# A change to a kernel

A Trainium2 kernel in Tile. Each change is traced through the code before it is run; then its result is given, and at the end why.

## The inputs

The reference program's inputs, by name, type and shape:

~~~text
L0_attn_x: float32 [16, 256, 128]
L0_attn_ln_g: float32 [128]
L0_attn_ln_b: float32 [128]
L0_attn_w_qkv: float32 [1024, 128]
L0_attn_w_out: float32 [128, 512]
L0_ffn_router_w: float32 [128, 8]
L0_ffn_router_b: float32 [8]
L0_ffn_sw1: float32 [128, 256]
L0_ffn_sb1: float32 [256]
L0_ffn_sw2: float32 [256, 128]
L0_ffn_sb2: float32 [128]
L0_ffn_rw1: float32 [8, 128, 256]
L0_ffn_rb1: float32 [8, 256]
L0_ffn_rw2: float32 [8, 256, 128]
L0_ffn_rb2: float32 [8, 128]
L1_attn_ln_w: float32 [128]
L1_attn_ln_b: float32 [128]
L1_attn_uv_w: float32 [640, 128]
L1_attn_uv_b: float32 [640]
L1_attn_gamma: float32 [2, 128]
L1_attn_beta: float32 [2, 128]
L1_attn_w: float32 [127]
L1_attn_o_w: float32 [128, 256]
L1_attn_o_b: float32 [128]
L1_ffn_gate_w: float32 [32, 128]
L1_ffn_gate_bias: float32 [32]
L1_ffn_expert_gate: float32 [32, 64, 128]
L1_ffn_expert_up: float32 [32, 64, 128]
L1_ffn_expert_down: float32 [32, 128, 64]
L1_ffn_shared_gate: float32 [128, 128]
L1_ffn_shared_up: float32 [128, 128]
L1_ffn_shared_down: float32 [128, 128]
~~~

## The kernel

This version passes the check below.

~~~python
import math
from contextlib import ExitStack
import numpy as np
import concourse.bass as bass
import concourse.tile as tile
from concourse import mybir
from concourse.masks import make_identity
from concourse._compat import with_exitstack
F32 = mybir.dt.float32
I32 = mybir.dt.int32
U32 = mybir.dt.uint32
AF = mybir.ActivationFunctionType
ALU = mybir.AluOpType
AX = mybir.AxisListType
PSUM = bass.MemoryType.PSUM
P = 128
B, N, D = 16, 256, 128
T = B * N
G = 512
NG = T // G
NC = G // P
HEADS, DH = 8, 64
E0, H0 = 8, 256
E1, I1 = 32, 64
NGRP = 4
GE = E1 // NGRP
RT = 256
NT0 = 2 * T // RT + E0 - 1
W0 = 2 * H0 + 2
EPS = 1e-5
NEG = -3.4028234663852886e38
TAKEN = -(2.0 ** 127)
ROUTED = 2.5
VEC = {}
for _n, _k in (("ln_g", 1), ("ln_b", 1), ("sb1", 2), ("sb2", 1), ("ln_w1", 1), ("ln_b1", 1),
               ("ub", 2), ("bb", 1), ("bsb", 1), ("g", 2), ("gs", 2), ("be", 2), ("bes", 2), ("ob", 1)):
    VEC[_n] = (sum(k for _, k in VEC.values()), _k)
NVEC = sum(k for _, k in VEC.values())
@with_exitstack
def two_layers(ctx: ExitStack, tc: tile.TileContext, a: dict, out: bass.AP):
    nc = tc.nc
    x_d = a["x"]
    const = ctx.enter_context(tc.tile_pool(name="const", bufs=1))
    keep = ctx.enter_context(tc.tile_pool(name="keep", bufs=NG))
    small = ctx.enter_context(tc.tile_pool(name="small", bufs=4))
    ps = ctx.enter_context(tc.tile_pool(name="ps", bufs=1, space=PSUM))
    rows = ctx.enter_context(tc.tile_pool(name="rows", bufs=2, space=bass.MemoryType.DRAM))
    banks = {"s": 2, "t": 2, "o": 1, "mm": 3}
    turn = [["mm"], 0]
    def bank(tag, name):
        return ps.tile([P, G], F32, tag=tag, name=name, bufs=banks[tag])
    def mm_tile(name):
        tags, n = turn
        turn[1] += 1
        return bank(tags[n % len(tags)], name)
    def acc_tile(name):
        return bank("t", name)
    def load(name, shape, src=None, eng=None, pool=const):
        t = pool.tile(shape, F32, tag=name, name=name)
        (eng or nc.scalar).dma_start(out=t, in_=a[name] if src is None else src)
        return t
    xs = []
    for g in range(NG):
        xg = const.tile([P, NC, D], F32, tag=f"x{g}", name=f"x{g}")
        xs.append(xg)
    x_r = x_d.rearrange("(g c p) d -> g p c d", p=P, c=NC)
    nc.sync.dma_start(out=xs[0], in_=x_r[0])
    vec = load("vec", [P, NVEC])
    first = ExitStack()
    w_a = first.enter_context(tc.tile_pool(name="w_a", bufs=1))
    wv = load("wv", [P, 512], pool=w_a)
    wqk = load("wqk", [P, 512], pool=w_a)
    wqks = load("wqks", [P, 512], pool=w_a)
    cosq = load("cosq", [P, N], pool=w_a, eng=nc.sync)
    sinq = load("sinq", [P, N], pool=w_a, eng=nc.sync)
    cosk = load("cosk", [P, N], pool=w_a, eng=nc.sync)
    sink = load("sink", [P, N], pool=w_a, eng=nc.sync)
    mask = load("mask", [P, 2, N], pool=w_a, eng=nc.sync)
    wo = load("wo", [P, 4, D], pool=w_a)
    rtw = load("rtw", [P, E0])
    rtb = load("rtb", [P, NC, E0], src=a["rtb"].partition_broadcast(P))
    tie0 = load("tie0", [P, E0 * E0], src=a["tie0"].partition_broadcast(P))
    for g in range(1, NG):
        nc.sync.dma_start(out=xs[g], in_=x_r[g])
    upper = load("upper", [P, P])
    steps = load("steps", [P, T // RT], src=a["steps"].partition_broadcast(P))
    tiles = load("tiles", [P, NT0], src=a["tiles"].partition_broadcast(P))
    sw1 = load("sw1", [P, H0])
    sw2 = load("sw2", [P, 2, D])
    rb2 = load("rb2", [E0, D])
    gtw = load("gtw", [P, E1])
    gtb = load("gtb", [P, NC, E1], src=a["gtb"].partition_broadcast(P))
    tieg = load("tieg", [P, NGRP * NGRP], src=a["tieg"].partition_broadcast(P))
    def col(name, i=0):
        at = VEC[name][0] + i
        return vec[:, at : at + 1]
    ident = const.tile([P, P], F32, tag="ident", name="ident")
    make_identity(nc, ident)
    mhalf = const.tile([P, NC], F32, tag="mhalf", name="mhalf")
    nc.gpsimd.memset(mhalf, -0.5)
    ones = const.tile([P, P], F32, tag="ones", name="ones")
    nc.gpsimd.memset(ones, 1.0)
    xn_all = w_a.tile([P, NG * NC, D], F32, tag="xn_all", name="xn_all")
    r2_all = const.tile([P, NG, NC], F32, tag="r2_all", name="r2_all")
    rk_all = const.tile([P, NG * NC, E0], F32, tag="rk_all", name="rk_all")
    pr_all = const.tile([P, NG * NC, E0], F32, tag="pr_all", name="pr_all")
    w0_all = const.tile([P, NG * NC, E0], F32, tag="w0_all", name="w0_all")
    slot_w = const.tile([P, 2, NG * NC], F32, tag="slot_w", name="slot_w")
    slot_at = const.tile([P, 2, NG * NC], U32, tag="slot_at", name="slot_at")
    tile_off = const.tile([P, NT0], I32, tag="tile_off", name="tile_off")
    x_rows = rows.tile([NT0 * RT, D], F32, tag="x_rows", name="x_rows", bufs=1)
    y_rows = rows.tile([NT0 * RT, D], F32, tag="y_rows", name="y_rows", bufs=1)
    def normalise(dst, src, name):
        st = small.tile([P, NC, 6], F32, tag="bst", name=f"bst_{name}")
        mv = small.tile([P, NC, 2], F32, tag="bmv", name=f"bmv_{name}")
        for c in range(NC):
            nc.vector.bn_stats(out=st[:, c, :], in_=src[:, c, :])
        for c in range(NC):
            nc.vector.bn_aggr(out=mv[:, c, :], in_=st[:, c, :])
        ve = small.tile([P, NC], F32, tag="bve", name=f"bve_{name}")
        nc.vector.tensor_scalar(ve, mv[:, :, 1], EPS, None, ALU.add)
        rs = small.tile([P, NC], F32, tag="brs", name=f"brs_{name}")
        nc.gpsimd.tensor_tensor(rs, ve, mhalf, ALU.pow)
        for c in range(NC):
            nc.vector.tensor_scalar(
                dst[:, c, :], src[:, c, :], mv[:, c, 0:1], rs[:, c : c + 1], ALU.subtract, ALU.mult
            )
        return mv[:, :, 1], rs
    def again(r2, var, rs, name):
        ve = small.tile([P, NC], F32, tag="bve2", name=f"bve2_{name}")
        nc.vector.tensor_tensor(ve, rs, rs, ALU.mult)
        nc.vector.tensor_tensor(ve, ve, var, ALU.mult)
        nc.vector.tensor_scalar(ve, ve, EPS, None, ALU.add)
        nc.gpsimd.tensor_tensor(r2, ve, mhalf, ALU.pow)
    def scaled(dst, src, r2):
        for c in range(NC):
            nc.vector.tensor_scalar(dst[:, c, :], src[:, c, :], r2[:, c : c + 1], None, ALU.mult)
    def transposed(src, name):
        t = mm_tile(name)
        for c in range(NC):
            nc.tensor.transpose(t[:, c * P : (c + 1) * P], src[:, c, :], ident)
        return t
    def weights_transposed(w, n, pool, name):
        t = mm_tile(f"{name}_ps")
        for c in range(NC):
            nc.tensor.transpose(t[:n, c * P : (c + 1) * P], w[:, c, :], ident)
        s = pool.tile([n, G], F32, tag=name, name=name)
        nc.vector.tensor_copy(s, t[:n, :])
        return s
    def stored(wT, n, name):
        d = rows.tile([n, G], F32, tag=f"rows{n}", name=f"rows_{name}")
        nc.sync.dma_start(out=d, in_=wT)
        return d
    def before(rank, v, tie, n, name):
        v_o = v.unsqueeze(2).to_broadcast([P, NC, n, n])
        v_i = v.unsqueeze(3).to_broadcast([P, NC, n, n])
        gt = small.tile([P, NC, n, n], F32, tag=f"gt{n}", name=f"gt_{name}", bufs=2)
        eq = small.tile([P, NC, n, n], F32, tag=f"eq{n}", name=f"eq_{name}", bufs=2)
        nc.vector.tensor_tensor(gt, v_o, v_i, ALU.is_gt)
        nc.vector.tensor_tensor(eq, v_o, v_i, ALU.is_equal)
        nc.vector.tensor_tensor(
            eq.rearrange("p c i j -> p c (i j)"),
            eq.rearrange("p c i j -> p c (i j)"),
            tie.unsqueeze(1).to_broadcast([P, NC, n * n]),
            ALU.mult,
        )
        nc.vector.tensor_tensor(gt, gt, eq, ALU.add)
        nc.vector.tensor_reduce(rank, gt, AX.X, ALU.add)
    def route0(g, xnT):
        ps_r = mm_tile(f"rt_{g}")
        ps_r = ps_r[:, : NC * E0].rearrange("p (c e) -> p c e", e=E0)
        for c in range(NC):
            nc.tensor.matmul(ps_r[:, c, :], xnT[:, c * P : (c + 1) * P], rtw, start=True, stop=True)
        yield
        lg = small.tile([P, NC, E0], F32, tag="lg", name=f"lg_{g}")
        nc.vector.tensor_tensor(lg, ps_r, rtb, ALU.add)
        mx = small.tile([P, NC], F32, tag="rmx", name=f"rmx_{g}")
        nc.vector.tensor_reduce(mx, lg, AX.X, ALU.max)
        nc.vector.tensor_tensor(lg, lg, mx.unsqueeze(2).to_broadcast([P, NC, E0]), ALU.subtract)
        pr = pr_all[:, g * NC : (g + 1) * NC, :]
        nc.scalar.activation(pr, lg, AF.Exp)
        yield
        sm = small.tile([P, NC], F32, tag="rsm", name=f"rsm_{g}")
        nc.vector.tensor_reduce(sm, pr, AX.X, ALU.add)
        nc.vector.reciprocal(sm, sm)
        nc.vector.tensor_tensor(pr, pr, sm.unsqueeze(2).to_broadcast([P, NC, E0]), ALU.mult)
        before(rk_all[:, g * NC : (g + 1) * NC, :], pr, tie0, E0, f"r0_{g}")
        yield
    scattered = []
    def places0(wk):
        nch = NG * NC
        fl = lambda t: t.rearrange("p n e -> p (n e)")
        top, sel = (wk.tile([P, nch, E0], F32, tag=f"m{i}", name=f"m{i}", bufs=1) for i in range(2))
        nc.vector.tensor_scalar(fl(sel), fl(rk_all), 2.0, None, ALU.is_lt)
        nc.vector.tensor_scalar(fl(top), fl(rk_all), 0.0, None, ALU.is_equal)
        nc.vector.tensor_tensor(fl(w0_all), fl(sel), fl(pr_all), ALU.mult)
        acc = sel
        for i in range(5):
            k = 1 << i
            nxt = wk.tile([P, nch, E0], F32, tag=f"cum{i % 2}", name=f"cum{i}", bufs=1)
            nc.vector.tensor_copy(nxt[:, :k, :], acc[:, :k, :])
            nc.vector.tensor_tensor(nxt[:, k:, :], acc[:, k:, :], acc[:, : nch - k, :], ALU.add)
            acc = nxt
        ex = wk.tile([P, nch, E0], F32, tag="ex", name="ex", bufs=1)
        nc.vector.tensor_tensor(ex, acc, sel, ALU.subtract)
        pos_ps = mm_tile("pos_ps")[:, : nch * E0]
        nc.tensor.matmul(pos_ps, upper, fl(sel), start=True, stop=False)
        nc.tensor.matmul(pos_ps, ones, fl(ex), start=False, stop=True)
        cnt = mm_tile("cnt_ps")[:, :E0]
        nc.tensor.matmul(cnt, ones, acc[:, nch - 1, :], start=True, stop=True)
        ns = T // RT
        full = wk.tile([P, E0, ns], F32, tag="full", name="full", bufs=1)
        nc.vector.tensor_tensor(
            full, cnt.unsqueeze(2).to_broadcast([P, E0, ns]), steps.unsqueeze(1).to_broadcast([P, E0, ns]), ALU.is_gt
        )
        used = wk.tile([P, E0], F32, tag="used", name="used", bufs=1)
        nc.vector.tensor_reduce(used, full, AX.X, ALU.add)
        low = wk.tile([P, E0, E0], F32, tag="low", name="low", bufs=1)
        nc.vector.tensor_tensor(
            low, used.unsqueeze(1).to_broadcast([P, E0, E0]), tie0.rearrange("p (i j) -> p i j", j=E0), ALU.mult
        )
        begin = wk.tile([P, E0], F32, tag="begin", name="begin", bufs=1)
        nc.vector.tensor_reduce(begin, low, AX.X, ALU.add)
        row0 = wk.tile([P, E0], F32, tag="row0", name="row0", bufs=1)
        nc.vector.tensor_scalar(row0, begin, float(RT), None, ALU.mult)
        pos = wk.tile([P, nch, E0], F32, tag="pos", name="pos", bufs=1)
        nc.vector.tensor_tensor(
            pos, pos_ps.rearrange("p (n e) -> p n e", e=E0), row0.unsqueeze(1).to_broadcast([P, nch, E0]), ALU.add
        )
        nc.vector.tensor_tensor(fl(sel), fl(sel), fl(top), ALU.subtract)
        for s, m in enumerate((top, sel)):
            at = wk.tile([P, nch, E0], F32, tag="at", name=f"at{s}", bufs=1)
            nc.vector.tensor_tensor(at, m, pos, ALU.mult)
            atr = wk.tile([P, nch], F32, tag="atr", name=f"atr{s}", bufs=1)
            nc.vector.tensor_reduce(atr, at, AX.X, ALU.add)
            nc.vector.tensor_copy(slot_at[:, s, :], atr)
        for s, m in enumerate((top, sel)):
            nc.vector.tensor_tensor(m, m, pr_all, ALU.mult)
            nc.vector.tensor_reduce(slot_w[:, s, :], m, AX.X, ALU.add)
        le = wk.tile([P, NT0, E0], F32, tag="le", name="le", bufs=1)
        nc.vector.tensor_tensor(
            le, begin.unsqueeze(1).to_broadcast([P, NT0, E0]), tiles.unsqueeze(2).to_broadcast([P, NT0, E0]), ALU.is_le
        )
        ex_t = wk.tile([P, NT0], F32, tag="ex_t", name="ex_t", bufs=1)
        nc.vector.tensor_reduce(ex_t, le, AX.X, ALU.add)
        nc.vector.tensor_scalar(ex_t, ex_t, -1.0, None, ALU.add)
        off = wk.tile([P, NT0], F32, tag="off", name="off", bufs=1)
        nc.vector.tensor_scalar(off, ex_t, float(P), None, ALU.mult)
        nc.vector.tensor_copy(tile_off, off)
    def scatter0(n):
        for s in range(2):
            ins = nc.gpsimd.indirect_dma_start(
                out=x_rows, out_offset=bass.IndirectOffsetOnAxis(ap=slot_at[:, s, n : n + 1], axis=0),
                in_=xn_all[:, n, :], in_offset=None, bounds_check=NT0 * RT - 1, oob_is_err=True,
            )
            if scattered:
                tc.declare_no_dep(ins.ins, group="places", reason="no two of them write the same row")
            tc.add_to_no_dep_group("places", ins.ins)
            scattered.append(ins)
    yTs, xnTs = [], []
    with first as pa:
        wk = pa.enter_context(tc.tile_pool(name="wkA", bufs=2))
        def routed(g):
            xn = xn_all[:, g * NC : (g + 1) * NC, :]
            again(r2_all[:, g, :], *normalise(xn, xs[g], f"a{g}"), f"b{g}")
            yield
            t = transposed(xn, f"xnT_{g}")
            xnT = keep.tile([P, G], F32, tag="xnT", name=f"xnTs_{g}")
            nc.scalar.copy(xnT, t)
            xnTs.append(xnT)
            yield
            yield from route0(g, xnT)
        xhTs0, vs, oTs, heads = {}, {}, {}, {}
        def prepare(g):
            xh = wk.tile([P, NC, D], F32, tag="xh", name=f"xh_{g}")
            scaled(xh, xn_all[:, g * NC : (g + 1) * NC, :], r2_all[:, g, :])
            yield
            t = transposed(xh, f"xhT_{g}")
            xhT = wk.tile([P, G], F32, tag="xhT", name=f"xhTs_{g}")
            nc.scalar.activation(xhT, t, AF.Identity, bias=col("ln_b"), scale=col("ln_g"))
            xhTs0[g] = xhT
            vs[g] = wk.tile([P, NC, 512], F32, tag="v", name=f"v_{g}")
            yield
        def values(g, c):
            pv = mm_tile(f"pv_{g}_{c}")
            nc.tensor.matmul(pv, xhTs0[g][:, c * P : (c + 1) * P], wv, start=True, stop=True)
            later.append(lambda: nc.scalar.copy(vs[g][:, c, :], pv))
        def over(t):
            return t.unsqueeze(1).to_broadcast([P, 2, N])
        later, turning = [], []
        def rotated(n):
            g, hp = divmod(n, 4)
            h = slice(hp * P, (hp + 1) * P)
            pq = mm_tile(f"pq_{g}_{hp}")
            nc.tensor.matmul(pq, wqk[:, h], xhTs0[g], start=True, stop=True)
            pw = mm_tile(f"pw_{g}_{hp}")
            nc.tensor.matmul(pw, wqks[:, h], xhTs0[g], start=True, stop=True)
            heads[n] = got = []
            def half(what, cs, sn, eng):
                r = wk.tile([P, 2, N], F32, tag=f"rot{what}", name=f"{what}_{g}_{hp}", bufs=3)
                s = wk.tile([P, 2, N], F32, tag="rots", name=f"s{what}_{g}_{hp}", bufs=3)
                nc.vector.tensor_tensor(r, pq.rearrange("p (b n) -> p b n", n=N), over(cs), ALU.mult)
                nc.vector.tensor_tensor(s, pw.rearrange("p (b n) -> p b n", n=N), over(sn), ALU.mult)
                eng.tensor_tensor(r, r, s, ALU.add)
                got.append(r)
            turning.extend((
                lambda: half("q", cosq, sinq, nc.gpsimd), lambda: half("k", cosk, sink, nc.vector)
            ))
        def scores(s):
            q, k = heads[s // 2]
            b = s % 2
            pr = wk.tile([P, 2, 2, N], F32, tag="pr", name=f"p_{s}", bufs=3)
            mx = small.tile([P, 4], F32, tag="amx", name=f"mx_{s}")
            nm = small.tile([P, 4], F32, tag="anm", name=f"nm_{s}")
            sp = [bank("s", f"s_{s}_{h}").rearrange("p (i j) -> p i j", j=N) for h in range(2)]
            for i in range(2):
                for h in range(2):
                    rows = slice(h * DH, (h + 1) * DH)
                    nc.tensor.matmul(
                        sp[h][:, i, :], q[rows, b, i * P : (i + 1) * P], k[rows, b, :], start=True, stop=True
                    )
            for h in range(2):
                for i in range(2):
                    nc.vector.tensor_tensor_reduce(
                        out=pr[:, h, i, :], in0=sp[h][:, i, :], in1=mask[:, i, :], scale=1.0, scalar=NEG,
                        op0=ALU.add, op1=ALU.max, accum_out=mx[:, 2 * h + i : 2 * h + i + 1],
                    )
                nc.vector.tensor_scalar(nm[:, 2 * h : 2 * h + 2], mx[:, 2 * h : 2 * h + 2], -1.0, None, ALU.mult)
            return pr, nm
        def exponentials(s, pr, nm):
            sm = small.tile([P, 4], F32, tag="asm", name=f"sm_{s}")
            for n in range(4):
                row = pr[:, n // 2, n % 2, :]
                nc.scalar.activation(
                    row, row, AF.Exp, bias=nm[:, n : n + 1], scale=1.0, accum_out=sm[:, n : n + 1]
                )
            return sm
        def divided(s, pr, sm):
            nc.vector.reciprocal(sm, sm)
            for n in range(4):
                row = pr[:, n // 2, n % 2, :]
                nc.vector.tensor_scalar(row, row, sm[:, n : n + 1], None, ALU.mult)
        def turned0(s, pr):
            tps = []
            for h in range(2):
                tp = bank("t", f"t_{s}_{h}")
                for j in range(2):
                    for i in range(2):
                        at = j * N + i * P
                        nc.tensor.transpose(tp[:, at : at + P], pr[:, h, i, j * P : (j + 1) * P], ident)
                tps.append(tp)
            return tps
        def evicted(s, tps):
            pT = wk.tile([P, 2, 2, N], F32, tag="pT", name=f"pT_{s}")
            for h in range(2):
                nc.scalar.copy(pT[:, h].rearrange("p j i -> p (j i)"), tps[h])
            return pT
        def attended(s, pT):
            g, (hp, b) = s // 8, divmod(s % 8, 2)
            if s % 8 == 0:
                oTs[g] = wk.tile([P, 4, G], F32, tag="oT", name=f"oT_{g}")
            op = bank("o", f"o_{s}")[:, :N]
            for j in range(2):
                for h in range(2):
                    nc.tensor.matmul(
                        op[h * DH : (h + 1) * DH, :],
                        vs[g][:, 2 * b + j, (2 * hp + h) * DH : (2 * hp + h + 1) * DH],
                        pT[:, h, j, :], start=(j == 0), stop=(j == 1),
                    )
            nc.scalar.copy(oTs[g][:, hp, b * N : (b + 1) * N], op)
        def project(g):
            oT = oTs.pop(g)
            yp = mm_tile(f"y0_{g}")
            for hp in range(4):
                nc.tensor.matmul(yp, wo[:, hp, :], oT[:, hp, :], start=(hp == 0), stop=(hp == 3))
            yT = keep.tile([P, G], F32, tag="yT", name=f"yT_{g}")
            nc.scalar.activation(yT, yp, AF.Identity, bias=col("sb2"))
            yTs.append(yT)
        NS = NG * 8
        sc, pTs, sms = {}, {}, {}
        order = mybir.EngineType
        with tc.manual_schedule(engines={order.PE, order.DVE, order.Activation, order.Pool}):
            routing = {g: routed(g) for g in range(NG)}
            preparing = {g: prepare(g) for g in range(NG)}
            def step(gens, g, n=1):
                if 0 <= g < NG:
                    for _ in range(n):
                        next(gens[g], None)
            step(routing, 0)
            step(preparing, 0, 2)
            rotated(0)
            for f in turning:
                f()
            turning.clear()
            step(routing, 0, 2)
            step(routing, 1)
            step(preparing, 1)
            for c in range(NC):
                values(0, c)
            for f in later:
                f()
            later.clear()
            step(routing, 0, 2)
            step(routing, 1)
            rotated(1)
            for s in range(-2, NS + 1):
                g, r = divmod(s, 8)
                if 0 <= s < NS:
                    tps = turned0(s, sc.pop(s)[0])
                if 0 <= s + 1 < NS:
                    sms[s + 1] = exponentials(s + 1, *sc[s + 1])
                if 0 <= s < NS:
                    pTs[s] = evicted(s, tps)
                for f in later:
                    f()
                later.clear()
                for f in turning:
                    f()
                turning.clear()
                if s < 0:
                    step(routing, 1, 2)
                else:
                    step(routing, 2 * g + 2 + r // 4, (1, 1, 1, 2)[r % 4])
                if r == 0:
                    step(preparing, g + 1)
                if s >= 0 and r == 6:
                    step(preparing, g + 2)
                if 0 <= s + 1 < NS:
                    divided(s + 1, sc[s + 1][0], sms.pop(s + 1))
                if s + 2 < NS:
                    sc[s + 2] = scores(s + 2)
                if s >= 1:
                    attended(s - 1, pTs.pop(s - 1))
                if s % 2 and 2 <= (s + 5) // 2 < NS // 2:
                    rotated((s + 5) // 2)
                if s < 0:
                    continue
                if r == 2 and g:
                    project(g - 1)
                if r in (4, 6) and g + 1 < NG:
                    values(g + 1, r - 4)
                    values(g + 1, r - 3)
                if s == 10:
                    zero = w_a.tile([P, 2 * D], F32, tag="zero", name="zero")
                    nc.gpsimd.memset(zero, 0.0)
                    x_r0 = x_rows.rearrange("(t p c) d -> p t (c d)", p=P, c=2)
                    nc.sync.dma_start(out=x_r0, in_=zero.unsqueeze(1).to_broadcast([P, NT0, 2 * D]))
                if s == 26:
                    places0(wk)
                if 27 <= s < 59:
                    scatter0(s - 27)
            project(NG - 1)
    turn[0] = ["mm", "s", "mm", "o", "mm", "s"]
    late = ctx.enter_context(tc.tile_pool(name="late", bufs=1))
    spread = ctx.enter_context(tc.tile_pool(name="spread", bufs=4))
    uvu = load("uvu", [P, 256], pool=late, eng=nc.sync)
    uvv = load("uvv", [P, 256], pool=late, eng=nc.sync)
    uvb = load("uvb", [P, P], pool=late, eng=nc.sync)
    uvs = load("uvs", [P, P], pool=late, eng=nc.sync)
    vb = load("vb", [P, 256], src=a["vb"].partition_broadcast(P), pool=late, eng=nc.sync)
    cosr = load("cosr", [P, N], pool=late, eng=nc.sync)
    sinr = load("sinr", [P, N], pool=late, eng=nc.sync)
    biasT = load("biasT", [P, 2, N], pool=late, eng=nc.sync)
    ow = load("ow", [P, 2, D], pool=late, eng=nc.sync)
    sg = load("sg", [P, P], pool=late, eng=nc.sync)
    su = load("su", [P, P], pool=late, eng=nc.sync)
    sd = load("sd", [P, D], pool=late, eng=nc.sync)
    with ExitStack() as pb:
        wk = pb.enter_context(tc.tile_pool(name="wkB", bufs=2))
        def shared0(g):
            wT = weights_transposed(w0_all[:, g * NC : (g + 1) * NC], E0, wk, "wT0")
            yp = acc_tile(f"y1_{g}")
            nc.tensor.matmul(yp, rb2, wT, start=True, stop=False)
            for c in range(2):
                hp = mm_tile(f"hs_{g}_{c}")
                nc.tensor.matmul(hp, sw1[:, c * P : (c + 1) * P], xnTs[g], start=True, stop=True)
                h = wk.tile([P, G], F32, tag="hs", name=f"hss_{g}_{c}", bufs=4)
                nc.scalar.activation(h, hp, AF.Gelu, bias=col("sb1", c))
                nc.tensor.matmul(yp, sw2[:, c, :], h, start=False, stop=(c == 1))
            nc.vector.tensor_tensor(yTs[g], yTs[g], yp, ALU.add)
        xr = x_rows.rearrange("(t c p) d -> t p c d", p=P, c=2)
        yr = y_rows.rearrange("(t c p) d -> t p c d", p=P, c=2)
        offs = {}
        def fetched(t):
            if t % 8 == 0:
                n = min(8, NT0 - t)
                got = nc.values_load_multi_w_load_instructions(
                    tile_off[0:1, t : t + n], engines=[mybir.EngineType.SP], min_val=0, max_val=(E0 - 1) * P,
                    skip_runtime_bounds_check_because="a count of comparisons, from 0 to 7, times 128",
                )[1]
                for i in range(n):
                    offs[t + i] = got[i]
            we = wk.tile([P, W0], F32, tag="we", name=f"we_{t}", bufs=6)
            nc.sync.dma_start(out=we, in_=a["ex0"][bass.ds(offs[t], P), :])
            xt = wk.tile([P, 2, D], F32, tag="xt", name=f"xt_{t}", bufs=6)
            ins = nc.sync.dma_start(out=xt, in_=xr[t])
            for sc in scattered:
                tc.add_manual_dep(
                    ins.ins, sc.ins.name, mybir.DependencyInfo(mybir.DependencyClass.Sync, mybir.DependencyReason.DATA),
                    reason="rows from all tokens",
                )
            return we, xt
        def turned(t, we, xt):
            tp = mm_tile(f"xtT_{t}")[:, :RT]
            for c in range(2):
                nc.tensor.transpose(tp[:, c * P : (c + 1) * P], xt[:, c, :], ident)
            xT = wk.tile([P, RT], F32, tag="xT", name=f"xT_{t}", bufs=4)
            nc.vector.tensor_copy(xT, tp)
            return we, xT
        def hidden(t, we, xT):
            hp = mm_tile(f"h0_{t}").rearrange("p (c t) -> p c t", t=RT)
            h = wk.tile([P, 2, RT], F32, tag="h", name=f"h0s_{t}", bufs=4)
            for c in range(2):
                nc.tensor.matmul(hp[:, c, :], we[:, c * P : (c + 1) * P], xT, start=True, stop=True)
            for c in range(2):
                at = 2 * H0 + c
                nc.scalar.activation(h[:, c, :], hp[:, c, :], AF.Gelu, bias=we[:, at : at + 1])
            return we, h
        def down(t, we, h):
            yp = mm_tile(f"yr_{t}")[:, : 2 * D].rearrange("p (c d) -> p c d", d=D)
            for ch in range(2):
                for c in range(2):
                    nc.tensor.matmul(
                        yp[:, ch, :], h[:, c, ch * P : (ch + 1) * P], we[:, H0 + c * D : H0 + (c + 1) * D],
                        start=(c == 0), stop=(c == 1),
                    )
            y = wk.tile([P, 2, D], F32, tag="yt", name=f"yt_{t}", bufs=4)
            nc.vector.tensor_copy(y, yp)
            nc.sync.dma_start(out=yr[t], in_=y)
        for g in range(NG):
            shared0(g)
        stage = [fetched, turned, hidden, down]
        at = [0, 4, 5, 6]
        state = {}
        for t in range(NT0 + at[-1]):
            for f, d in zip(stage, at):
                i = t - d
                if 0 <= i < NT0:
                    state[i] = f(i, *state.get(i, ()))
        eg = load("eg", [P, E1 // 2, P], pool=late, eng=nc.sync)
        eu = load("eu", [P, E1 // 2, P], pool=late, eng=nc.sync)
        ed = load("ed", [P, E1 // 2, D], pool=late, eng=nc.sync)
    with ExitStack() as pc:
        wk = pc.enter_context(tc.tile_pool(name="wkC", bufs=2))
        xn1Ts, xhTs, scs = {}, {}, {}
        def finish0(g):
            yg = wk.tile([P, NC * 2, D], F32, tag="yg", name=f"yg_{g}", bufs=1)
            for c in range(NC):
                for s in range(2):
                    nc.gpsimd.indirect_dma_start(
                        out=yg[:, 2 * c + s, :], out_offset=None, in_=y_rows,
                        in_offset=bass.IndirectOffsetOnAxis(
                            ap=slot_at[:, s, g * NC + c : g * NC + c + 1], axis=0
                        ),
                        bounds_check=NT0 * RT - 1, oob_is_err=True,
                    )
            yield
            t = transposed(yTs[g].rearrange("p (c t) -> p c t", t=P), f"yt_{g}")
            nc.vector.tensor_tensor(xs[g], xs[g], t.rearrange("p (c d) -> p c d", d=D), ALU.add)
            for c in range(NC):
                for s in range(2):
                    nc.vector.scalar_tensor_tensor(
                        xs[g][:, c, :], yg[:, 2 * c + s, :], slot_w[:, s, g * NC + c : g * NC + c + 1],
                        xs[g][:, c, :], ALU.mult, ALU.add,
                    )
            yield
            xn = wk.tile([P, NC, D], F32, tag="xn", name=f"xn1_{g}")
            r2 = small.tile([P, NC], F32, tag="brs2", name=f"brs2_{g}")
            again(r2, *normalise(xn, xs[g], f"c{g}"), f"d{g}")
            nc.gpsimd.tensor_tensor(xs[g], xs[g], xn, ALU.add)
            t = transposed(xn, f"xn1T_{g}")
            xnT = wk.tile([P, G], F32, tag="xn1T", name=f"xn1Ts_{g}")
            nc.scalar.copy(xnT, t)
            xn1Ts[g] = xnT
            yield
            xh = wk.tile([P, NC, D], F32, tag="xh", name=f"xh1_{g}")
            scaled(xh, xn, r2)
            t = transposed(xh, f"xh1T_{g}")
            xhT = wk.tile([P, G], F32, tag="xh1T", name=f"xh1Ts_{g}")
            nc.scalar.activation(xhT, t, AF.Identity, bias=col("ln_b1"), scale=col("ln_w1"))
            xhTs[g] = xhT
            yield
            gl = mm_tile(f"gl_{g}")
            for c in range(NC):
                nc.tensor.matmul(
                    gl[:, c * E1 : (c + 1) * E1], xnT[:, c * P : (c + 1) * P], gtw, start=True, stop=True
                )
            sc = wk.tile([P, NC, E1], F32, tag="sc", name=f"sc_{g}")
            nc.scalar.activation(sc.rearrange("p c e -> p (c e)"), gl[:, : NC * E1], AF.Sigmoid)
            scs[g] = sc
            yield
        def route1(g):
            sc = scs[g]
            ch = small.tile([P, NC, E1], F32, tag="ch", name=f"ch_{g}")
            nc.vector.tensor_tensor(ch, sc, gtb, ALU.add)
            t8 = small.tile([P, NC * NGRP, 8], F32, tag="t8", name=f"t8_{g}")
            chg = ch.rearrange("p c (q e) -> p (c q) e", e=GE)
            for n in range(NC * NGRP):
                nc.vector.max(out=t8[:, n, :], in_=chg[:, n, :])
            gs = small.tile([P, NC, NGRP], F32, tag="gsum", name=f"gs_{g}")
            nc.vector.tensor_tensor(gs.rearrange("p c q -> p (c q)"), t8[:, :, 0], t8[:, :, 1], ALU.add)
            rk = small.tile([P, NC, NGRP], F32, tag="grk", name=f"grk_{g}")
            before(rk, gs, tieg, NGRP, f"r1_{g}")
            nc.vector.tensor_scalar(rk, rk, 2.0, None, ALU.is_lt)
            nc.vector.tensor_tensor(
                chg, chg, rk.rearrange("p c q -> p (c q)").unsqueeze(2).to_broadcast([P, NC * NGRP, GE]), ALU.mult
            )
            nc.vector.tensor_scalar(ch, ch, 0.0, None, ALU.add)
            m8 = small.tile([P, NC, 8], F32, tag="m8", name=f"m8_{g}")
            rp = small.tile([P, NC, E1], F32, tag="rp", name=f"rp_{g}")
            for c in range(NC):
                nc.vector.max(out=m8[:, c, :], in_=ch[:, c, :])
            for c in range(NC):
                nc.vector.match_replace(
                    out=rp[:, c, :], in_to_replace=m8[:, c, :], in_values=ch[:, c, :], imm_value=TAKEN
                )
            w = small.tile([P, NC, E1], F32, tag="w1", name=f"w1_{g}")
            nc.vector.scalar_tensor_tensor(w, rp, TAKEN, sc, ALU.is_equal, ALU.mult)
            sm = small.tile([P, NC], F32, tag="wsm", name=f"wsm_{g}")
            nc.vector.tensor_reduce(sm, w, AX.X, ALU.add)
            nc.vector.tensor_scalar(sm, sm, 1e-20, None, ALU.add)
            nc.vector.reciprocal(sm, sm)
            nc.vector.tensor_tensor(w, w, sm.unsqueeze(2).to_broadcast([P, NC, E1]), ALU.mult)
            nc.vector.tensor_scalar(w, w, ROUTED, None, ALU.mult)
            d = stored(weights_transposed(w, E1, wk, "wT1"), E1, f"r1_{g}")
            got = []
            pairs = d.rearrange("(n two) t -> two n t", two=2)
            for q in range(E1 // 4):
                bc = spread.tile([P, 2, G], F32, tag="bc", name=f"bc1_{g}_{q}")
                for h in range(2):
                    nc.sync.dma_start(
                        out=bc[h * I1 : (h + 1) * I1],
                        in_=pairs[h, 2 * q : 2 * q + 2, :].partition_broadcast(I1),
                    )
                got.append(bc)
            return got
        def gau(g, zp):
            xhT = xhTs[g]
            u = wk.tile([P, 2, G], F32, tag="u", name=f"u_{g}", bufs=1)
            base = []
            for what, w, b in (("b", uvb, col("bb")), ("s", uvs, col("bsb"))):
                pb_ = mm_tile(f"pb{what}_{g}")
                nc.tensor.matmul(pb_, w, xhT, start=True, stop=True)
                t = wk.tile([P, G], F32, tag=f"base{what}", name=f"base{what}_{g}", bufs=1)
                nc.scalar.activation(t, pb_, AF.Silu, bias=b)
                base.append(t)
            v = wk.tile([P, NC, 256], F32, tag="v1", name=f"v1_{g}")
            for c2 in range(NC // 2):
                pv = mm_tile(f"pv1_{g}_{c2}").rearrange("p (c e) -> p c e", e=256)
                for c in range(2):
                    at = (2 * c2 + c) * P
                    nc.tensor.matmul(pv[:, c, :], xhT[:, at : at + P], uvv, start=True, stop=True)
                vv = v[:, 2 * c2 : 2 * c2 + 2, :]
                nc.vector.tensor_tensor(vv, pv, vb.unsqueeze(1).to_broadcast([P, 2, 256]), ALU.add)
                nc.scalar.activation(vv, vv, AF.Silu)
            for e in range(2):
                pu = mm_tile(f"pu_{g}_{e}")
                nc.tensor.matmul(pu, uvu[:, e * P : (e + 1) * P], xhT, start=True, stop=True)
                nc.scalar.activation(u[:, e, :], pu, AF.Silu, bias=col("ub", e))
            qk = []
            for n in range(2):
                r = wk.tile([P, 2, N], F32, tag=f"r1{n}", name=f"r1{n}_{g}")
                s = wk.tile([P, 2, N], F32, tag="r1s", name=f"r1s{n}_{g}")
                rf, sf = (t.rearrange("p b n -> p (b n)") for t in (r, s))
                nc.vector.tensor_scalar(rf, base[0], col("g", n), col("be", n), ALU.mult, ALU.add)
                nc.vector.tensor_scalar(sf, base[1], col("gs", n), col("bes", n), ALU.mult, ALU.add)
                nc.vector.tensor_tensor(r, r, cosr.unsqueeze(1).to_broadcast([P, 2, N]), ALU.mult)
                nc.gpsimd.tensor_tensor(s, s, sinr.unsqueeze(1).to_broadcast([P, 2, N]), ALU.mult)
                nc.gpsimd.tensor_tensor(r, r, s, ALU.add)
                qk.append(r)
            q, k = qk
            gated = wk.tile([P, 2, G], F32, tag="gated", name=f"gated_{g}")
            yield
            kerns = []
            for b in range(2):
                sp = mm_tile(f"s1_{g}_{b}")
                for j in range(2):
                    nc.tensor.matmul(
                        sp[:, j * N : (j + 1) * N], k[:, b, j * P : (j + 1) * P], q[:, b, :], start=True, stop=True
                    )
                kn = wk.tile([P, 2, N], F32, tag="kn", name=f"kn_{g}_{b}")
                kf = kn.rearrange("p j i -> p (j i)")
                nc.vector.scalar_tensor_tensor(
                    kf, sp, 1.0 / math.sqrt(128.0), biasT.rearrange("p j i -> p (j i)"), ALU.mult, ALU.add
                )
                nc.vector.scalar_tensor_tensor(kf, kf, 0.0, kf, ALU.max, ALU.mult)
                kerns.append(kn)
            yield
            for b in range(2):
                op = mm_tile(f"o1_{g}_{b}").rearrange("p (e i) -> p e i", i=N)
                for e in range(2):
                    for j in range(2):
                        nc.tensor.matmul(
                            op[:, e, :], v[:, 2 * b + j, e * P : (e + 1) * P], kerns[b][:, j, :],
                            start=(j == 0), stop=(j == 1),
                        )
                at = slice(b * N, (b + 1) * N)
                nc.vector.tensor_tensor(gated[:, :, at], op, u[:, :, at], ALU.mult)
            yield
            for e in range(2):
                nc.tensor.matmul(zp, ow[:, e, :], gated[:, e, :], start=False, stop=False)
            yield
        def finish1(g, zp):
            z = wk.tile([P, G], F32, tag="z", name=f"z_{g}", bufs=1)
            nc.scalar.activation(z, zp, AF.Identity, bias=col("ob"))
            t = transposed(z.rearrange("p (c t) -> p c t", t=P), f"zt_{g}")
            o = wk.tile([P, NC, D], F32, tag="o", name=f"out_{g}")
            nc.vector.tensor_tensor(o, xs[g], t.rearrange("p (c d) -> p c d", d=D), ALU.add)
            nc.sync.dma_start(out=out.rearrange("(g c p) d -> g p c d", p=P, c=NC)[g], in_=o)
        last = None
        for _ in finish0(0):
            pass
        wT = None
        for g in range(NG):
            xnT = xn1Ts[g]
            zp = acc_tile(f"z_{g}")
            queue = []
            attention = gau(g, zp)
            if g == 0:
                wT = route1(0)
                next(attention)
                next(attention)
            wT_next = None
            coming = finish0(g + 1) if g + 1 < NG else None
            for n in range(-1, E1 // 2):
                wg, wu, wd = (sg, su, sd) if n < 0 else (eg[:, n, :], eu[:, n, :], ed[:, n, :])
                gp = mm_tile(f"g1_{g}_{n}")
                nc.tensor.matmul(gp, wg, xnT, start=True, stop=True)
                up = mm_tile(f"u1_{g}_{n}")
                nc.tensor.matmul(up, wu, xnT, start=True, stop=True)
                h = wk.tile([P, G], F32, tag="h1", name=f"h1_{g}_{n}", bufs=4)
                nc.scalar.activation(h, gp, AF.Silu)
                nc.vector.tensor_tensor(h, h, up, ALU.mult)
                if n >= 0:
                    nc.vector.tensor_tensor(h, h, wT[n // 2][:, n % 2, :], ALU.mult)
                queue.append((wd, h))
                if len(queue) > 2:
                    w, r = queue.pop(0)
                    nc.tensor.matmul(zp, w, r, start=(n == 1), stop=False)
                if n == 0 and last is not None:
                    finish1(*last)
                if n in (2, 5, 8, 11) and not (g == 0 and n < 8):
                    next(attention)
                if n in (-1, 3, 4, 6, 7) and coming is not None:
                    next(coming)
                if n == 9 and g + 1 < NG:
                    wT_next = route1(g + 1)
            for w, r in queue:
                nc.tensor.matmul(zp, w, r, start=False, stop=(r is queue[-1][1]))
            wT = wT_next
            last = (g, zp)
        finish1(*last)
def _tables():
    f = np.float32
    c = {}
    inv = (f(1.0) / (10000.0 ** (np.arange(0, DH, 2) / DH)).astype(f)).astype(f)
    t = np.arange(3 * P, dtype=f)
    ang = (t[:, None] * inv[None, :]).astype(f).astype(np.float64)
    sbase = (np.arange(0, DH, 2) + 0.4 * DH) / (1.4 * DH)
    scale = sbase[None, :] ** ((t[:, None] - 192.0) / 64.0)
    def rows(m):
        return np.ascontiguousarray(np.tile(m.T, (4, 1)).astype(f))
    sign = np.repeat([-1.0, 1.0, -1.0, 1.0], 32)[:, None].astype(f)
    q, k = slice(P, 3 * P), slice(0, 2 * P)
    c["cosq"] = rows(np.cos(ang[q]) * scale[q] * DH ** -0.5)
    c["sinq"] = rows(np.sin(ang[q]) * scale[q] * DH ** -0.5) * sign
    c["cosk"] = rows(np.cos(ang[k]) / scale[k])
    c["sink"] = rows(np.sin(ang[k]) / scale[k]) * sign
    i, j = np.arange(N)[:, None], np.arange(N)[None, :]
    m = np.where(np.abs(i - j) > P, f(NEG), f(0)).astype(f)
    c["mask"] = m.reshape(2, P, N).transpose(1, 0, 2)
    inv = (10000.0 ** (np.arange(64) / 64)).astype(f)
    ang = (np.arange(N, dtype=f)[:, None] * inv[None, :]).astype(f).astype(np.float64)
    c["cosr"] = np.tile(np.cos(ang).T, (2, 1)).astype(f)
    c["sinr"] = np.concatenate([-np.sin(ang).T, np.sin(ang).T]).astype(f)
    c["upper"] = np.triu(np.ones((P, P), f), 1)
    c["steps"], c["tiles"] = np.arange(T // RT, dtype=f) * RT, np.arange(NT0, dtype=f)
    for name, n in (("tie0", E0), ("tieg", NGRP)):
        c[name] = np.tril(np.ones((n, n), f), -1).reshape(-1)
    return {n: np.ascontiguousarray(v, dtype=f) for n, v in c.items()}
def _laid_out(v):
    d = {}
    d["x"] = v["L0_attn_x"].reshape(T, D)
    qk, vv = v["L0_attn_w_qkv"][:512], v["L0_attn_w_qkv"][512:]
    d["wqk"] = qk.T
    d["wqks"] = qk.reshape(HEADS, 2, 32, D)[:, ::-1].reshape(512, D).T
    d["wv"] = vv.T
    d["wo"] = v["L0_attn_w_out"].T.reshape(4, P, D).transpose(1, 0, 2)
    d["rtw"] = v["L0_ffn_router_w"]
    d["rtb"] = np.tile(v["L0_ffn_router_b"], (NC, 1))
    d["sw1"] = v["L0_ffn_sw1"]
    d["sw2"] = v["L0_ffn_sw2"].reshape(2, P, D).transpose(1, 0, 2)
    d["ex0"] = np.concatenate([
        v["L0_ffn_rw1"], v["L0_ffn_rw2"].reshape(E0, 2, P, D).transpose(0, 2, 1, 3).reshape(E0, P, H0),
        v["L0_ffn_rb1"].reshape(E0, 2, P).transpose(0, 2, 1)], axis=2).reshape(E0 * P, W0)
    d["rb2"] = v["L0_ffn_rb2"]
    uw, ub = v["L1_attn_uv_w"], v["L1_attn_uv_b"]
    def swap(m):
        return np.concatenate([m[64:], m[:64]])
    d["uvu"], d["uvv"] = uw[:256].T, uw[256:512].T
    d["uvb"], d["uvs"] = uw[512:].T, swap(uw[512:]).T
    d["vb"] = ub[256:512]
    w = v["L1_attn_w"]
    diagonals = np.concatenate([np.repeat(w[:1], 65), w, w, np.repeat(w[126:], 192)])
    toeplitz = np.lib.stride_tricks.sliding_window_view(diagonals[::-1], N)[::-1]
    d["biasT"] = toeplitz.reshape(2, P, N).transpose(1, 0, 2)
    d["ow"] = v["L1_attn_o_w"].T.reshape(2, P, D).transpose(1, 0, 2)
    d["gtw"] = v["L1_ffn_gate_w"].T
    d["gtb"] = np.tile(v["L1_ffn_gate_bias"], (NC, 1))
    for n, src in (("eg", "expert_gate"), ("eu", "expert_up")):
        d[n] = v["L1_ffn_" + src].reshape(E1 // 2, P, D).transpose(2, 0, 1)
    d["ed"] = v["L1_ffn_expert_down"].reshape(E1 // 2, 2, D, I1).transpose(1, 3, 0, 2).reshape(P, E1 // 2, D)
    d["sg"], d["su"] = v["L1_ffn_shared_gate"].T, v["L1_ffn_shared_up"].T
    d["sd"] = v["L1_ffn_shared_down"].T
    ga, be = v["L1_attn_gamma"], v["L1_attn_beta"]
    cols = {
        "ln_g": v["L0_attn_ln_g"], "ln_b": v["L0_attn_ln_b"], "sb1": v["L0_ffn_sb1"].reshape(2, P),
        "sb2": v["L0_ffn_sb2"], "ln_w1": v["L1_attn_ln_w"],
        "ln_b1": v["L1_attn_ln_b"], "ub": ub[:256].reshape(2, P), "bb": ub[512:], "bsb": swap(ub[512:]),
        "g": ga, "gs": np.stack([swap(r) for r in ga]), "be": be, "bes": np.stack([swap(r) for r in be]),
        "ob": v["L1_attn_o_b"],
    }
    d["vec"] = np.concatenate([cols[n].reshape(-1, P) for n in VEC]).T
    return {n: np.ascontiguousarray(m) for n, m in d.items()}
def kernel(**inputs):
    import concourse.bacc as _bacc
    from concourse.bass_utils import run_bass_kernel_spmd as _run
    arrays = {**_laid_out({n: np.asarray(m) for n, m in inputs.items()}), **_tables()}
    nc = _bacc.Bacc("TRN2", target_bir_lowering=False, num_devices=1)
    given, args = {}, {}
    for name, m in arrays.items():
        given[f"in_{name}_dram"] = m
        args[name] = nc.dram_tensor(f"in_{name}_dram", m.shape, mybir.dt.from_np(m.dtype), kind="ExternalInput").ap()
    got = nc.dram_tensor("out_0_dram", (T, D), F32, kind="ExternalOutput").ap()
    with tile.TileContext(nc) as tc:
        two_layers(tc, args, got)
    r = _run(nc, [given], core_ids=[0])
    return r.results[0]["out_0_dram"].reshape(B, N, D)
~~~

## The check

Each version is built for the chip and then run in the instruction-level simulator with its race detector on. The run must end, and the outputs must be finite and agree with the reference within bounds. A version can fail by a data race, a semaphore race, a deadlock, NaN or inf, wrong values, a read of memory that it has not written, or a refusal by the build. The simulator fills memory that was never written with NaN and refuses most reads of bytes that still belong to an earlier tile. Tile gives a tile its slot at its first write; tiles of one tag take their slots in the order in which the code first writes them, while other ready work may be reordered; a deadlock over slots is found when the kernel is built.

## Change 1, to the kernel above

~~~diff
--- before.py
+++ after.py
@@ -194,6 +194,7 @@
         nc.vector.tensor_scalar(fl(sel), fl(rk_all), 2.0, None, ALU.is_lt)
         nc.vector.tensor_scalar(fl(top), fl(rk_all), 0.0, None, ALU.is_equal)
         nc.vector.tensor_tensor(fl(w0_all), fl(sel), fl(pr_all), ALU.mult)
+        yield
         acc = sel
         for i in range(5):
             k = 1 << i
@@ -201,6 +202,8 @@
             nc.vector.tensor_copy(nxt[:, :k, :], acc[:, :k, :])
             nc.vector.tensor_tensor(nxt[:, k:, :], acc[:, k:, :], acc[:, : nch - k, :], ALU.add)
             acc = nxt
+            if i == 2:
+                yield
         ex = wk.tile([P, nch, E0], F32, tag="ex", name="ex", bufs=1)
         nc.vector.tensor_tensor(ex, acc, sel, ALU.subtract)
         pos_ps = mm_tile("pos_ps")[:, : nch * E0]
@@ -208,6 +211,7 @@
         nc.tensor.matmul(pos_ps, ones, fl(ex), start=False, stop=True)
         cnt = mm_tile("cnt_ps")[:, :E0]
         nc.tensor.matmul(cnt, ones, acc[:, nch - 1, :], start=True, stop=True)
+        yield
         ns = T // RT
         full = wk.tile([P, E0, ns], F32, tag="full", name="full", bufs=1)
         nc.vector.tensor_tensor(
@@ -227,6 +231,7 @@
         nc.vector.tensor_tensor(
             pos, pos_ps.rearrange("p (n e) -> p n e", e=E0), row0.unsqueeze(1).to_broadcast([P, nch, E0]), ALU.add
         )
+        yield
         nc.vector.tensor_tensor(fl(sel), fl(sel), fl(top), ALU.subtract)
         for s, m in enumerate((top, sel)):
             at = wk.tile([P, nch, E0], F32, tag="at", name=f"at{s}", bufs=1)
@@ -234,9 +239,11 @@
             atr = wk.tile([P, nch], F32, tag="atr", name=f"atr{s}", bufs=1)
             nc.vector.tensor_reduce(atr, at, AX.X, ALU.add)
             nc.vector.tensor_copy(slot_at[:, s, :], atr)
+        yield
         for s, m in enumerate((top, sel)):
             nc.vector.tensor_tensor(m, m, pr_all, ALU.mult)
             nc.vector.tensor_reduce(slot_w[:, s, :], m, AX.X, ALU.add)
+        yield
         le = wk.tile([P, NT0, E0], F32, tag="le", name="le", bufs=1)
         nc.vector.tensor_tensor(
             le, begin.unsqueeze(1).to_broadcast([P, NT0, E0]), tiles.unsqueeze(2).to_broadcast([P, NT0, E0]), ALU.is_le
@@ -247,6 +254,7 @@
         off = wk.tile([P, NT0], F32, tag="off", name="off", bufs=1)
         nc.vector.tensor_scalar(off, ex_t, float(P), None, ALU.mult)
         nc.vector.tensor_copy(tile_off, off)
+        yield
     def scatter0(n):
         for s in range(2):
             ins = nc.gpsimd.indirect_dma_start(
@@ -420,7 +428,13 @@
                 if s < 0:
                     step(routing, 1, 2)
                 else:
-                    step(routing, 2 * g + 2 + r // 4, (1, 1, 1, 2)[r % 4])
+                    if s % 4 == 0:
+                        step(routing, s // 4 + 1)
+                    step(routing, s // 4 + 2)
+                if s == 25:
+                    placing = places0(wk)
+                if 25 <= s < 32:
+                    next(placing)
                 if r == 0:
                     step(preparing, g + 1)
                 if s >= 0 and r == 6:
@@ -445,10 +459,8 @@
                     nc.gpsimd.memset(zero, 0.0)
                     x_r0 = x_rows.rearrange("(t p c) d -> p t (c d)", p=P, c=2)
                     nc.sync.dma_start(out=x_r0, in_=zero.unsqueeze(1).to_broadcast([P, NT0, 2 * D]))
-                if s == 26:
-                    places0(wk)
-                if 27 <= s < 59:
-                    scatter0(s - 27)
+                if 31 <= s < 63:
+                    scatter0(s - 31)
             project(NG - 1)
     turn[0] = ["mm", "s", "mm", "o", "mm", "s"]
     late = ctx.enter_context(tc.tile_pool(name="late", bufs=1))
@@ -527,8 +539,7 @@
             y = wk.tile([P, 2, D], F32, tag="yt", name=f"yt_{t}", bufs=4)
             nc.vector.tensor_copy(y, yp)
             nc.sync.dma_start(out=yr[t], in_=y)
-        for g in range(NG):
-            shared0(g)
+        shared0(0)
         stage = [fetched, turned, hidden, down]
         at = [0, 4, 5, 6]
         state = {}
@@ -537,6 +548,8 @@
                 i = t - d
                 if 0 <= i < NT0:
                     state[i] = f(i, *state.get(i, ()))
+        for g in range(1, NG):
+            shared0(g)
         eg = load("eg", [P, E1 // 2, P], pool=late, eng=nc.sync)
         eu = load("eu", [P, E1 // 2, P], pool=late, eng=nc.sync)
         ed = load("ed", [P, E1 // 2, D], pool=late, eng=nc.sync)
~~~

### Trace

1. The diff, hunk by hunk.
 - `places0` becomes a generator with seven `yield`s: after `w0_all`; inside the cumulative loop at `i == 2`; after the `cnt` matmul; after `pos`; after `slot_at`; after `slot_w`; after `tile_off`.
 - The routing steps change to one step of `s // 4 + 2` per `s`, plus one of `s // 4 + 1` at every fourth `s`.
 - `placing = places0(wk)` is created at `s == 25` and advanced once for each of s = 25..31, after `turning` and before `divided`.
 - The call at `s == 26` goes, and `scatter0` moves to s = 31..62.
 - `shared0(0)` stays ahead of the routed-tile loop; `shared0(1..7)` moves behind it.
 - No new operand or shape appears. The `mm` PSUM tag (`banks = {"s": 2, "t": 2, "o": 1, "mm": 3}`) is held over different stretches.

2. Is every routing generator finished before the first read of `rk_all` and `pr_all`? `routed` has five yields: after `again`, after `xnTs.append`, and three in `route0`, the last following `before(...)`. Five `next` calls therefore finish the work. Index 0 gets 1 + 2 + 2 = 5 in the preamble. Index 1 gets two there and four at s = -2, -1; its extra step at s = 0 returns the default of `next(gens[g], None)`. Index 2 gets s = 0..3 and the fifth at s = 4. Index 7 gets s = 20..23 and the fifth at s = 24. Index 8 is stopped by `0 <= g < NG`. The first `next(placing)` at s = 25 comes after all of it, so the inputs are written.

3. Does the count of `next(placing)` run past the generator? s = 25, 26, 27, 28, 29, 30, 31 are seven calls for seven yields. The seventh stops at the yield after `nc.vector.tensor_copy(tile_off, off)`, and no StopIteration is raised. `slot_at` is written in the fifth part, at s = 29, and the first `scatter0(0)` is at s = 31; the last is `scatter0(31)` at s = 62, inside `range(-2, 65)`. All 32 chunks go out.

4. Which `mm` tiles are live across the new yields? The third part, at s = 27, runs `pos_ps = mm_tile("pos_ps")` and `cnt = mm_tile("cnt_ps")`. Here `turn[0]` is still `["mm"]`, so both take a bank of the three under `mm`. Their readers lie beyond the yield: `full` reads `cnt`, and `pos` reads `pos_ps`. Both are in the fourth part, at s = 28. Two of the three banks are therefore held from s = 27 to the fourth part.

5. What else asks for `mm` between those points? At s = 27, g = 3 and r = 3. Routing index 8 does nothing, `preparing` needs r 0 or 6, `project` needs r = 2, and `values` needs r 4 or 6. But `if s % 2 and 2 <= (s + 5) // 2 < NS // 2` gives 27 odd, (32) // 2 = 16, and 16 < 32, so `rotated(16)` runs. It writes `pq` and then `pw`, two `mm` tiles, in PE order after the `cnt` matmul. Earlier `mm` tiles do not matter: `rotated(15)`'s pair from s = 25 is read by `turning` at s = 26, and `project(2)`'s at s = 26 is read by its activation.
 Bank by bank: `pos_ps` one, `cnt` another, `pq` the third. `pw` is the fourth tile and needs one of those three released.

6. Can any of the three be released before `pw` is needed? Their readers at s = 28, in the order written:
 - `for f in turning: f()` comes first. `half("q", ...)` does `tensor_tensor(r, pq..., over(cs))` on VectorE, then `tensor_tensor(s, pw..., over(sn))`. `half("k", ...)` reads `pq` and `pw` again.
 - `next(placing)` follows, with `full` (reader of `cnt`) and `pos` (reader of `pos_ps`), both on `nc.vector`.
 The bank of `pq` is free only after `half("k")`'s first product, which stands behind `half("q")`'s read of `pw`. The banks of `cnt` and `pos_ps` are free only after `full` and `pos`, which also stand behind that read. Every release that could give `pw` a bank is on VectorE, behind an instruction that needs `pw`.

7. Could VectorE take `full` and `pos` ahead of `half("q")`? They are ready by their data, so free reordering would dissolve the circle. The block, however, is under `tc.manual_schedule(engines={order.PE, order.DVE, order.Activation, order.Pool})`, which names both PE and DVE, so both keep the written order. On the chip the Trainium skill likewise states that VectorE's queue is strict FIFO. So: PE's `pw` matmul waits for a VectorE release; VectorE waits at the product reading `pw`. PE is in order too and cannot get past `pw`. The cycle is closed on every schedule that keeps these orders.

8. Did the previous code have the same overlap? There `places0` ran whole at s = 26, an even step with no `rotated`, and after `turning` had been drained. `pos_ps` and `cnt` were read before s = 27's `rotated(16)` in the VectorE order, with no read of a later `mm` tile between. The new yield at the matmuls is what separates the allocation from its readers by an odd step.

9. The moved `shared0`. Its inputs `w0_all`, `xnTs`, `yTs`, `sw1`, `sw2`, `rb2` are all written in the first phase. Its tiles `wT0` and `hs` come from `wkB`, still open after the tile loop. `yTs[g]` is updated before `finish0(g)` reads it in the next phase. This closes: each read still follows its writer.

10. The scratch under bufs=1 (`m0`, `m1`, `cum0`, `begin`, `pos`) lives longer, but each tag except `cum`, `at` and `atr` has one tile. `cum2` replaces `cum0` after `cum1` has read it, as the loop is written. Nothing else in `wkA` uses these tags, so the longer life is harmless.

11. Weighing: the routing counts, the generator count, the scatters and the moved shared expert all hold. The fault met first is the `mm` exhaustion at s = 27/28: `pos_ps`, `cnt` and `pq` fill three banks while `pw` waits on readers queued behind its own reader. The forecast is a deadlock over slots, to be found when the kernel is built. The remaining doubt is how strictly the manual schedule holds VectorE to written order.

Verdict before the run: it deadlocks (chance of passing: 6 in 100).

### Result

The version deadlocked.

~~~text
DeadlockException: Deadlock detected!
Tile pw_4_0_2232 (needed by I-2233, InstMatmult from kernel.py::305) is waiting for a slot of tag 'mm' of pool 'ps' (bufs=3); all of that tag's slots are held by cnt_ps_2202, pos_ps_2199, pq_4_0_2230.
If the tiles on a line above must be live at the same time, raise bufs= for their tag or give some of them another tag.
  line 848, in kernel: with tile.TileContext(nc) as tc:
~~~

## Trying a fix

Steps 4 to 7 found this fault: `pos_ps_2199`, `cnt_ps_2202` and `pq_4_0_2230`, the first tile of `rotated(16)`, hold the three `mm` slots while `pw_4_0_2232`, for matmul I-2233, needs a fourth. Moving the `yield` before both matmuls keeps their readers in the same part.

~~~diff
--- before.py
+++ after.py
@@ -207,4 +207,5 @@
         ex = wk.tile([P, nch, E0], F32, tag="ex", name="ex", bufs=1)
         nc.vector.tensor_tensor(ex, acc, sel, ALU.subtract)
+        yield
         pos_ps = mm_tile("pos_ps")[:, : nch * E0]
         nc.tensor.matmul(pos_ps, upper, fl(sel), start=True, stop=False)
@@ -212,5 +213,4 @@
         cnt = mm_tile("cnt_ps")[:, :E0]
         nc.tensor.matmul(cnt, ones, acc[:, nch - 1, :], start=True, stop=True)
-        yield
         ns = T // RT
         full = wk.tile([P, E0, ns], F32, tag="full", name="full", bufs=1)
~~~

At s = 28 `turning` reads `pq` and `pw` before part four allocates `pos_ps` and `cnt`, whose readers `full` and `pos` follow before `values(4, 0)` asks for `mm`. The seven yields still match the seven calls, and `slot_at` is still written at s = 29. No tile or buffer is added. The remaining risk is a second fault hidden by the build failure, such as in the moved `shared0` calls; it looks small. Chance of passing: 90 in 100.

The patched version passed the check.

The run confirms the moved `yield` and, with it, that the moved `shared0` calls and the later scatters pass; it was not on a chip. The patch cures the fault for the check. It gives up one overlap: both matmuls now share a part with `full` and `pos`, so VectorE no longer has the rest of a step between them. `route0` also yields before `lg` reads `ps_r`, but the patched version passed with that yield, so nothing needs mending there.

## Why change 1 failed

The deciding rule is the slot count of the `mm` tag together with the written order. A tile whose reader lies beyond a `yield` keeps its slot while the loop takes more tiles of that tag. `manual_schedule` names PE and DVE, so neither engine can reorder its way out.

Before the change the call of `places0` at `s == 26` ran whole, after `turning` and on a step without `rotated`, so both PSUM tiles had been read before the next pair was asked for.

On a chip. The build stops while the instructions are being ordered, so no program exists and nothing reaches a chip.

The trace in hindsight. The forecast was right, and its cause is the message's own. Steps 4 to 7 decided it, and step 8 named correctly what protected the earlier code.

The recount of routing steps, the seven `next` calls, the 32 scatters and the four `mm` tiles agrees.

The doubt kept in step 11, how strictly the manual schedule holds VectorE to written order, is settled for this case, since the build found no order that freed a slot. The patched version keeps the moved `shared0` calls, which supports step 9.

To carry over. When a block is cut into parts by yields, list the PSUM tiles whose readers fall beyond each yield. Then follow the tiles of the same tag that the loop takes before those readers, and count the ones still held against the tag's bufs. Where one more is needed than bufs allows, the build deadlocks only if every release that could make room stands behind an instruction that needs the waiting tile.
